# Two-layer image block: selective scans, gating, normalisation and 8-bit feed-forward

A Trainium2 kernel in raw Bass, and a series of changes to it. Each change is traced through the code, then its result is given.

The kernel runs two layers, and in each layer a `Fori` loop over `NB` = 16 images on every engine, after a `setup` that loads weights and prepares folded or quantised copies. For each image the sync engine loads `xtok`, the vector and scalar engines normalise it, and the tensor engine transposes, projects and convolves it. Six scans (`NST`) then run over 16 states and three chunks, with broadcasts in PSUM, `tensor_tensor_scan` on the vector engine and the product `hC` on GpSimd, summed back into PSUM. Most of the large buffers are views that share one SBUF `arena`, and numbered PSUM units alternate between two regions of three banks. Explicit semaphores order the engines; `v(name, n)` turns a count within one image into an absolute target by means of the per-image counts in `PER`.

## The inputs

The reference program's inputs, by name, type and shape:

~~~text
x: float32 [16, 48, 48, 96]
L0_conv_in_proj_w: float32 [384, 96]
L0_conv_conv_w: float32 [3, 3, 1, 192]
L0_conv_conv_b: float32 [192]
L0_conv_x_proj_w: float32 [4, 38, 192]
L0_conv_dt_proj_w: float32 [4, 192, 6]
L0_conv_dt_proj_b: float32 [4, 192]
L0_conv_A_log: float32 [4, 192, 16]
L0_conv_Ds: float32 [4, 192]
L0_conv_out_proj_w: float32 [96, 192]
L0_conv_e1_w: float32 [384, 192]
L0_conv_e1_b: float32 [384]
L0_conv_bn1_g: float32 [384]
L0_conv_bn1_b: float32 [384]
L0_conv_bn1_m: float32 [384]
L0_conv_bn1_v: float32 [384]
L0_conv_e2_w: float32 [3, 3, 1, 384]
L0_conv_e2_b: float32 [384]
L0_conv_bn2_g: float32 [384]
L0_conv_bn2_b: float32 [384]
L0_conv_bn2_m: float32 [384]
L0_conv_bn2_v: float32 [384]
L0_conv_e3_w: float32 [96, 384]
L0_conv_e3_b: float32 [96]
L0_conv_se1_w: float32 [48, 96]
L0_conv_se1_b: float32 [48]
L0_conv_se2_w: float32 [96, 48]
L0_conv_se2_b: float32 [96]
L0_ffn_W1: float32 [384, 96]
L0_ffn_b1: float32 [384]
L0_ffn_W2: float32 [96, 384]
L0_ffn_b2: float32 [96]
L1_conv_in_proj_w: float32 [384, 96]
L1_conv_conv_w: float32 [192, 1, 3, 3]
L1_conv_conv_b: float32 [192]
L1_conv_x_proj_w: float32 [4, 38, 192]
L1_conv_dt_proj_w: float32 [4, 192, 6]
L1_conv_dt_proj_b: float32 [4, 192]
L1_conv_A_logs: float32 [768, 16]
L1_conv_Ds: float32 [768]
L1_conv_out_norm_g: float32 [192]
L1_conv_out_norm_b: float32 [192]
L1_conv_out_proj_w: float32 [96, 192]
L1_ffn_W1: float32 [384, 96]
L1_ffn_b1: float32 [384]
L1_ffn_W2: float32 [96, 384]
L1_ffn_b2: float32 [96]
~~~

## The kernel

This version passes the check below. Parts that the changes do not touch are left out, as marked.

~~~python
from contextlib import ExitStack
import numpy as np
import concourse.bass as bass
from concourse import mybir
ALU = mybir.AluOpType
ACT = mybir.ActivationFunctionType
AX = mybir.AxisListType
F32 = mybir.dt.float32
BF16 = mybir.dt.bfloat16
F16 = mybir.dt.float16
FP8 = mybir.dt.float8e5
P = 128
NB, H, W, DM = 16, 48, 48, 96
L = H * W
TT = L // P
DIN, NS, DR = 192, 16, 6
DB = DIN - P
HID = 4 * DM
KT = HID // P
CH = 768
NC = L // CH
HALF = L // 2
SEG = 384
SEGROWS = SEG // W
PADW = W + 2
PAD = PADW * PADW
BANK = 512
NIT = NS * NC
NST = 6
PAIRS = 2
XP1 = 3 * 2 * NS + 2 * DR
XP2 = 3 * 2 * NS
COMMON = [("w_in", 448), ("w_xp1", PAIRS * 3 * XP1), ("w_xp2", PAIRS * 3 * XP2), ("w_dt", PAIRS * 3 * P),
# ... lines 34 to 43 left out
    return out, at
COLS = [columns(0), columns(1)]
WCOLS = max(COLS[0][1], COLS[1][1])
PER = {
    "x_loaded": 16, "out_stored": 16,
    "in_mean": 1, "in_scaled": 1, "in_centered": 1, "in_squared": 1, "in_var": 1, "in_vareps": 1, "in_sd": 1,
    "in_rstd": 1, "in_normed": 1,
    "ff_mean": 1, "ff_scaled": 1, "ff_centered": 1, "ff_squared": 1, "ff_var": 1, "ff_vareps": 1, "ff_sd": 1,
    "ff_rstd": 1, "ff_normed": 1,
    "unit_full": (37, 35),
    "xT_ready": 2, "pad_cleared": 1, "pad_filled": 4, "conv_tap": 9, "u_ready": 6,
    "st_hi": 8, "st_rest": 8, "st_mid": 8, "st_ready": 8,
    "pre_ready": 18, "pre_taken": 18, "sp_clamped": 18, "sp_exp": 18, "sp_ln": 18, "sp_sum": 18, "sp_w": 18,
    "sp_log1p": 18, "delta_ready": 18, "du_ready": 18,
    "c_bcast": 576, "b_bcast": 288, "c_copied": 576, "da_ready": 288, "dbu_ready": 288, "scanned": 288,
    "hc_ready": 288, "y_summed": 288, "y_full": 6, "y_taken": 6,
    "sz_ready": 4, "y_shifted": 1, "y_merged": 2, "gated": (2, 4),
    "t1_cleared": (1, 0), "t1_ready": (6, 0), "e2_tap": (27, 0), "t2_ready": (3, 0),
    "se_full": (4, 1), "se_mean": (1, 0), "se_hidden": (1, 0), "se_spread": (1, 0), "se_pre": (1, 0),
# ... lines 63 to 68 left out
def per(name, layer):
    k = PER[name]
    return k[layer] if isinstance(k, tuple) else k
def metaformer(nc, x, wpacks, consts_f, consts_b, mid, out):
    ctx = ExitStack()
    with ctx:
        sem = {n: ctx.enter_context(nc.semaphore(n)) for n in PER}
        def sb(name, shape, dt=F32):
            return ctx.enter_context(nc.sbuf_tensor(name, shape, dt))
# ... lines 78 to 101 left out
        XTOK, XT = 0, TT * DM
        U = XT + L
        Y = U + 3 * L
        DD = Y + 3 * L
        ST = DD + 4 * L
        SC = ST + 2 * L
        arena = sb("arena", [P, SC + 12 * CH])
        def view(at, n, dt=F32, rows=(0, P)):
            k = n * {F32: 4, BF16: 2, F16: 2, FP8: 1}[dt] // 4
            a = arena[rows[0]:rows[1], at:at + k]
            return a if dt == F32 else a.bitcast(dt)
        xtok = view(XTOK, TT * DM).rearrange("p (i d) -> p i d", d=DM)
        xT = view(XT, L, rows=(0, DM))
        u = [view(U + j * L, L) for j in range(3)]
        yacc = [view(Y + j * L, L) for j in range(3)]
        delta = [view(DD + k * L, L) for k in range(2)]
        du = [view(DD + (2 + k) * L, L) for k in range(2)]
        stacks = [[view(ST + p * L + k * (L // 2), L, BF16) for k in range(2)] for p in range(PAIRS)]
        dts = [view(ST + p * L, L, rows=(96, 96 + 2 * DR)) for p in range(PAIRS)]
        dA = [view(SC + k * CH, CH) for k in range(2)]
        dBu = [view(SC + (2 + k) * CH, CH) for k in range(2)]
        hs = [view(SC + (4 + k) * CH, CH) for k in range(2)]
        Csb = [view(SC + (6 + k) * CH, CH) for k in range(2)]
        hC = [view(SC + (8 + k) * CH, CH) for k in range(3)]
        sptmp = view(SC + 11 * CH, CH)
        xc = view(SC, TT * DM).rearrange("p (i d) -> p i d", d=DM)
        sq = view(SC + TT * DM, TT * DM).rearrange("p (i d) -> p i d", d=DM)
        pad = [view(DD + k * PAD, PAD).rearrange("p (r c) -> p r c", c=PADW) for k in range(2)]
        conv = view(Y, L)
        rest = [view(DD + 3 * L + k * HALF, HALF) for k in range(2)]
        sz = [view(ST + k * L, L) for k in range(2)]
        yshift = view(DD, L, rows=(0, DB))
# ... lines 134 to 146 left out
        ps = ctx.enter_context(nc.psum_tensor("ps", [P, 8 * BANK], F32))
        Y_AT, B_AT, C_AT = 0, 5 * BANK, 7 * BANK
        SMALL_AT = 6 * BANK
        def region(k):
            return (k % 2) * 3 * BANK
        def segs(k, rows=(0, P)):
            return ps[rows[0]:rows[1], region(k):region(k) + 3 * BANK].rearrange(
                "p (g x) -> p g x", x=BANK)[:, :, 0:SEG]
        def tok(k, dt=F32):
            return [ps[:, region(k) + g * BANK:region(k) + g * BANK + n * DM].rearrange(
                "p (i d) -> p i d", d=DM) for g, n in ((0, 5), (1, 4))]
        pair_b = ps[:, B_AT:B_AT + 2 * BANK].rearrange("p (g x) -> p g x", x=BANK)[:, :, 0:SEG]
        ps_c = ps[:, C_AT:C_AT + SEG]
        def halves(a):
            return a.rearrange("p (g x) -> p g x", x=SEG)
        block = ctx.enter_context(nc.Block())
        class At:
            layer, image = 0, 0
        def v(name, n):
            k = per(name, At.layer)
            base = 0 if At.layer == 0 else NB * per(name, 0)
            return At.image * k + (base + n)
        def wcol(name):
            at, n = COLS[At.layer][0][name]
            return wp[:, at:at + n]
        def hold(eng):
            eng.sem_inc(sem["passed"], 1)
        def images(eng, body):
            for layer in range(2):
                At.layer = layer
                At.image = 0
                setup(eng, layer)
                with eng.Fori(0, NB) as image:
                    At.image = image
                    body(layer)
        EPS_IN, EPS_FF, EPS_Y, EPS_BN = 1e-6, 1e-5, 1e-5, 1e-5
        SETUP = {}
        def setup(eng, layer):
            name = SETUP["engine"]
            if name == "sync":
                if layer == 1:
                    eng.wait_ge(sem["out_stored"], 16 * NB)
                eng.dma_start(wp[:, 0:COLS[layer][1]], wpacks[layer]).then_inc(sem["w_loaded"], 16)
                if layer == 0:
                    eng.dma_start(cf[:, :], consts_f).then_inc(sem["const_loaded"], 16)
                    eng.dma_start(cb[:, :], consts_b).then_inc(sem["const_loaded"], 16)
                return
            if name == "scalar":
                eng.wait_ge(sem["w_loaded"], 16 * (layer + 1))
                eng.activation(An[:, :], wcol("A_log"), ACT.Exp).then_inc(sem["A_exp"], 1)
                if layer == 0:
                    eng.wait_ge(sem["bn_eps"], 1)
                    eng.activation(folded[:, :, :], folded[:, :, :], ACT.Sqrt).then_inc(sem["bn_sd"], 1)
            if name == "vector":
                setup_vector(eng, layer)
            eng.wait_ge(sem["setup_done"], layer + 1)
            if name == "tensor":
                eng.wait_ge(sem["const_loaded"], 32)
        def setup_vector(dve, layer):
            dve.wait_ge(sem["w_loaded"], 16 * (layer + 1))
            dve.wait_ge(sem["const_loaded"], 32)
            dve.tensor_tensor(Dsum[:, :], wcol("Ds")[:, 0:3], wcol("Ds")[:, 3:6], ALU.add)
            for tap in range(9):
                dve.tensor_scalar(diag[:, tap, :], ident, wcol("conv_w")[:, 9 + tap:10 + tap], None, ALU.mult)
            dve.tensor_copy(w1q8[:, :], wcol("w1"), saturate=False)
            dve.tensor_copy(w2q8[:, :], wcol("w2"), saturate=False)
            dve.tensor_copy(b1q8[:, :], wcol("b1"), saturate=False)
            dve.tensor_copy(b2q8[:, :], wcol("b2"), saturate=False).then_inc(sem["w_rounded"], 1)
            dve.wait_ge(sem["w_rounded"], layer + 1)
            dve.tensor_copy(w1q[:, :], w1q8[:, :])
            dve.tensor_copy(w2q[:, :, :].rearrange("p k d -> p (k d)"), w2q8[:, :])
            dve.tensor_copy(b1q[:, :], b1q8[:, :])
            dve.tensor_copy(b2q[:, :], b2q8[:, :])
            if layer == 0:
                bn = [wcol(f"bn{k}").rearrange("p (q k) -> p q k", k=KT) for k in (1, 2)]
                for k in range(2):
                    i = dve.tensor_scalar(folded[:, k, :], bn[k][:, 4, :], EPS_BN, None, ALU.add)
                i.then_inc(sem["bn_eps"], 1)
                dve.wait_ge(sem["bn_sd"], 1)
                dve.reciprocal(folded[:, :, :], folded[:, :, :]).then_inc(sem["bn_step"], 1)
                dve.wait_ge(sem["bn_step"], 1)
                for k in range(2):
                    dve.tensor_tensor(fold[:, k, 0, :], folded[:, k, :], bn[k][:, 1, :], ALU.mult)
                    i = dve.tensor_tensor(fold[:, k, 1, :], bn[k][:, 0, :], bn[k][:, 3, :], ALU.subtract)
                i.then_inc(sem["bn_step"], 1)
                dve.wait_ge(sem["bn_step"], 2)
                for k in range(2):
                    i = dve.tensor_tensor(fold[:, k, 1, :], fold[:, k, 1, :], fold[:, k, 0, :], ALU.mult)
                i.then_inc(sem["bn_step"], 1)
                dve.wait_ge(sem["bn_step"], 3)
                for k in range(2):
                    dve.tensor_tensor(fold[:, k, 1, :], fold[:, k, 1, :], bn[k][:, 2, :], ALU.add)
            else:
                w_out = wcol("w_out").rearrange("p (k d) -> p k d", d=DM)
                for q, name in enumerate(("ng", "nb")):
                    for k in range(2):
                        dve.tensor_scalar(wgb[:, q, k, :], w_out[:, k, :], wcol(name)[:, k:k + 1], None, ALU.mult)
            dve.wait_ge(sem["A_exp"], layer + 1)
            dve.tensor_scalar(An[:, :], An[:, :], -1.0, None, ALU.mult).then_inc(sem["setup_done"], 1)
        @block.sync
        def _(sp):
            SETUP["engine"] = "sync"
            def body(layer):
                src, dst = (x, mid) if layer == 0 else (mid, out)
                sp.wait_ge(sem["o_ready"], v("o_ready", 0))
                hold(sp)
                sp.wait_ge(sem["out_stored"], v("out_stored", 0))
                hold(sp)
                sp.dma_start(xtok, src[image_at(), :, :, :]).then_inc(sem["x_loaded"], 16)
                sp.wait_ge(sem["o_ready"], v("o_ready", 1))
                hold(sp)
                sp.dma_start(dst[image_at(), :, :, :], xout).then_inc(sem["out_stored"], 16)
            def image_at():
                return At.image
            images(sp, body)
            sp.wait_ge(sem["out_stored"], 16 * 2 * NB)
        MEAN, VAR, SD = small[:, 0:TT], small[:, TT:2 * TT], small[:, 2 * TT:3 * TT]
        RSTD = small[:, 3 * TT:4 * TT]
        VARE = small[:, 4 * TT:5 * TT]
        MEANS = small[:, 5 * TT:6 * TT]
        def wide(stat):
            return stat.unsqueeze(2).to_broadcast([P, TT, DM])
        def ln_vector(dve, k, eps, target, **cast):
            dve.tensor_reduce(MEAN, xtok, AX.X, ALU.add).then_inc(sem[k + "_mean"], 1)
            dve.wait_ge(sem[k + "_mean"], v(k + "_mean", 1))
            dve.tensor_scalar(MEANS, MEAN, 1.0 / DM, None, ALU.mult).then_inc(sem[k + "_scaled"], 1)
            dve.wait_ge(sem[k + "_scaled"], v(k + "_scaled", 1))
            dve.tensor_tensor(xc, xtok, wide(MEANS), ALU.subtract).then_inc(sem[k + "_centered"], 1)
            dve.wait_ge(sem[k + "_squared"], v(k + "_squared", 1))
            dve.tensor_reduce(VAR, sq, AX.X, ALU.add).then_inc(sem[k + "_var"], 1)
            dve.wait_ge(sem[k + "_var"], v(k + "_var", 1))
            dve.tensor_scalar(VARE, VAR, 1.0 / DM, eps, ALU.mult, ALU.add).then_inc(sem[k + "_vareps"], 1)
            dve.wait_ge(sem[k + "_sd"], v(k + "_sd", 1))
            dve.reciprocal(RSTD, SD).then_inc(sem[k + "_rstd"], 1)
            dve.wait_ge(sem[k + "_rstd"], v(k + "_rstd", 1))
            hold(dve)
            dve.tensor_tensor(target, xc, wide(RSTD), ALU.mult, **cast).then_inc(sem[k + "_normed"], 1)
        def ln_scalar(act, k):
            act.wait_ge(sem[k + "_centered"], v(k + "_centered", 1))
# ... lines 286 to 288 left out
        def chunks(pair):
            return list(range(NC)) if pair == 0 else list(range(NC))[::-1]
# ... lines 291 to 297 left out
        U_XT, U_IN, U_CONV, U_XP, U_Z, U_TAIL = 0, 2, 6, 8, 16, 20
        U_E1, U_OUT0 = 20, 26
        U_MU, U_OUT1 = 20, 22
        U_Q = (28, 26)
        @block.tensor
        def _(pe):
# ... lines 304 to 321 left out
            def front(layer):
                pe.wait_ge(sem["o_ready"], v("o_ready", 0))
                pe.wait_ge(sem["in_normed"], v("in_normed", 1))
                for k in range(2):
                    claim(U_XT + k)
                    for i in range(9):
                        mm = pe.transpose(ps[0:DM, region(k) + i * P:region(k) + (i + 1) * P], xc[:, 9 * k + i, :], ident)
                    mm.then_inc(sem["unit_full"], 1)
                pe.wait_ge(sem["xT_ready"], v("xT_ready", 2))
                in_proj(U_IN, (0, P))
                for k in range(2):
                    claim(U_CONV + k)
                    pe.wait_ge(sem["pad_filled"], v("pad_filled", 4))
                    for g in range(3):
                        r = (3 * k + g) * SEGROWS
                        for tap in range(9):
                            dy, dx = tap // 3, tap % 3
                            mm = pe.matmul(segs(U_CONV + k)[:, g, :], diag[:, tap, :],
                                           pad[1][:, r + dy:r + dy + SEGROWS, dx:dx + W], start=(tap == 0), stop=(tap == 8))
                    mm.then_inc(sem["unit_full"], 1)
                pe.wait_ge(sem["u_ready"], v("u_ready", 6))
                for p in range(PAIRS):
                    for h in range(2):
                        for s, (name, m) in enumerate((("w_xp1", XP1), ("w_xp2", XP2))):
# ... lines 346 to 348 left out
                            for g in range(3):
                                for j in range(3):
                                    mm = pe.matmul(segs(k, (0, m))[:, g, :], w[:, p, j, :],
                                                   u[j][:, h * HALF + g * SEG:h * HALF + (g + 1) * SEG],
                                                   start=(j == 0), stop=(j == 2))
                            mm.then_inc(sem["unit_full"], 1)
            def in_proj(first, starts):
                for t, c in enumerate(starts):
                    m = P if first == U_IN or t == 0 else DB
                    for h in range(2):
                        k = first + 2 * t + h
                        claim(k)
                        for g in range(3):
                            mm = pe.matmul(segs(k, (0, m))[:, g, :], wcol("w_in")[0:DM, c:c + m],
                                           xT[:, h * HALF + g * SEG:h * HALF + (g + 1) * SEG], start=True, stop=True)
                        mm.then_inc(sem["unit_full"], 1)
            def pre_delta(s):
                p, j = s // 3, s % 3
# ... lines 367 to 369 left out
                for c in range(NC):
                    pe.wait_ge(sem["pre_taken"], v("pre_taken", 3 * s + c))
                    for g in range(2):
                        mm = pe.matmul(pair_b[:, g, :], w[96:96 + 2 * DR, p, j, :],
                                       dts[p][:, c * CH + g * SEG:c * CH + (g + 1) * SEG], start=True, stop=True)
                    mm.then_inc(sem["pre_ready"], 1)
            def spread(o, stack, j, n, at):
                return pe.matmul(o, sel[:, bass.ds(n * (2 * P) + j * DB, P)], stack[0:96, at:at + SEG], start=True, stop=True)
            def add_state(s, it, c, first, last):
                order = chunks(s // 3)
                for a, m in cuts(Y_AT + c * CH):
                    lo = c * CH + a
                    other = lo % BANK != 0 and order.index(c) > order.index(c - 1)
                    if lo % BANK == 0 and m < BANK and c + 1 < NC:
                        other = order.index(c) > order.index(c + 1)
                    mm = pe.matmul(ps[:, Y_AT + lo:Y_AT + lo + m], ident, hC[it % 3][:, a:a + m],
                                   start=first and not other, stop=last, skip_group_check=True)
                return mm
            def scan(s):
                p, j = s // 3, s % 3
                def step(n, c, it, add):
                    pe.wait_ge(sem["c_copied"], v("c_copied", 0) + it * 2)
                    spread(ps_c, stacks[p][1], j, n, c * CH).then_inc(sem["c_bcast"], 1)
                    pe.wait_ge(sem["dbu_ready"], v("dbu_ready", 0) + it)
                    spread(pair_b[:, 0, :], stacks[p][0], j, n, c * CH)
                    spread(pair_b[:, 1, :], stacks[p][0], j, n, c * CH + SEG).then_inc(sem["b_bcast"], 1)
                    if add is not None:
                        add()
                    pe.wait_ge(sem["c_copied"], v("c_copied", 0) + (it * 2 + 1))
                    spread(ps_c, stacks[p][1], j, n, c * CH + SEG).then_inc(sem["c_bcast"], 1)
                def take(it, c, k, first, last):
                    pe.wait_ge(sem["hc_ready"], v("hc_ready", 0) + (it + 1))
                    add_state(s, k, c, first, last).then_inc(sem["y_summed"], 1)
                base = NIT * s
                order = chunks(p)
                pe.wait_ge(sem["pre_taken"], v("pre_taken", 3 * s + 3))
                for k, c in enumerate(order):
                    step(0, c, base + k, None)
                pe.wait_ge(sem["y_taken"], v("y_taken", s))
                for k, c in enumerate(order):
                    step(1, c, base + 3 + k, lambda: take(base + k, c, k, True, False))
                with pe.Fori(1, NS // 2) as m:
                    for q in range(2):
                        for k, c in enumerate(order):
                            it = m * 6 + (base + 3 * q + k)
                            step(m * 2 + q, c, it, lambda: take(it + (0 - 3), c, k, False, False))
                for k, c in enumerate(order):
                    take(base + NIT - 3 + k, c, k, False, True)
            def tail(layer):
                pe.wait_ge(sem["y_taken"], v("y_taken", NST))
                in_proj(U_Z, (2 * P, 3 * P))
                if layer == 0:
                    branch()
                else:
                    norm()
                k = U_Q[layer]
                claim(k)
                pe.wait_ge(sem["xq_wide"], v("xq_wide", 1))
                pt = ps[:, region(k):region(k) + 3 * BANK].bitcast(BF16)
                for i in range(TT):
                    mm = pe.transpose(pt[0:DM, i * P:(i + 1) * P], xqb[:, i, :], ident_b)
                mm.then_inc(sem["unit_full"], 1)
                pe.wait_ge(sem["xqT_ready"], v("xqT_ready", 1))
                for t in range(KT):
                    for h in range(2):
                        k = U_Q[layer] + 1 + 2 * t + h
                        claim(k)
                        for g in range(3):
                            mm = pe.matmul(segs(k)[:, g, :], w1q[0:DM, t * P:(t + 1) * P],
                                           xqT[:, h * HALF + g * SEG:h * HALF + (g + 1) * SEG], start=True, stop=True)
                        mm.then_inc(sem["unit_full"], 1)
                pe.wait_ge(sem["h_ready"], v("h_ready", 6))
                for h in range(2):
                    k = U_Q[layer] + 7 + h
                    claim(k)
                    hold(pe)
                    for i in range(9):
                        for t in range(KT):
                            mm = pe.matmul(tok(k)[i // 5][:, i % 5, :], h8[t][:, 9 * h + i::TT], w2q[:, t, :],
                                           start=(t == 0), stop=(t == KT - 1))
                    mm.then_inc(sem["unit_full"], 1)
            def branch():
                e1 = wcol("e1").rearrange("p (k m) -> p k m", k=2)
                pe.wait_ge(sem["gated"], v("gated", 2))
                for t in range(KT):
                    for h in range(2):
                        k = U_E1 + 2 * t + h
                        claim(k)
                        for g in range(3):
                            cols = slice(h * HALF + g * SEG, h * HALF + (g + 1) * SEG)
                            pe.matmul(segs(k)[:, g, :], e1[:, 0, t * P:(t + 1) * P], yg[0][:, cols], start=True, stop=False)
                            mm = pe.matmul(segs(k)[:, g, :], e1[0:DB, 1, t * P:(t + 1) * P], yg[1][:, cols],
                                           start=False, stop=True)
                        mm.then_inc(sem["unit_full"], 1)
                e3 = wcol("e3").rearrange("p (k d) -> p k d", d=DM)
                pe.wait_ge(sem["t2_ready"], v("t2_ready", 3))
# ... lines 466 to 476 left out
                for h in range(2):
                    k = U_OUT0 + h
                    claim(k)
                    for i in range(9):
# ... lines 481 to 483 left out
                        for t in range(KT):
                            mm = pe.matmul(o, t2[t][:, 9 * h + i::TT], e3s[:, t, :], start=False, stop=(t == KT - 1))
                    mm.then_inc(sem["unit_full"], 1)
            def norm():
                pe.wait_ge(sem["y_merged"], v("y_merged", 2))
# ... lines 489 to 512 left out
            def body(layer):
                front(layer)
                for s in range(NST):
                    pre_delta(s)
                    scan(s)
                tail(layer)
            images(pe, body)
        @block.scalar
        def _(act):
            SETUP["engine"] = "scalar"
            def full(k):
                act.wait_ge(sem["unit_full"], v("unit_full", k + 1))
            def rows_of(k):
                return slice(k * (H // 2), (k + 1) * (H // 2))
            def front(layer):
# ... lines 528 to 558 left out
                for p in range(PAIRS):
                    for h in range(2):
                        for s in range(2):
# ... lines 562 to 570 left out
                            act.copy(stacks[p][s][32:64, cols], rest[n % 2][32:64, :])
                            act.copy(stacks[p][s][64:96, cols], rest[n % 2][64:96, :]).then_inc(sem["st_mid"], 1)
            def softplus(s):
                dl, e = delta[s % 2], du[s % 2]
# ... lines 575 to 579 left out
                    act.wait_ge(sem["sp_exp"], v("sp_exp", n + 1))
                    act.wait_ge(sem["delta_ready"], v("delta_ready", n))
                    act.activation(sptmp, e[:, cols], ACT.Ln, bias=1.0).then_inc(sem["sp_ln"], 1)
            def scan(s):
                p = s // 3
                dl = delta[s % 2]
                base = NIT * s
                act.wait_ge(sem["delta_ready"], v("delta_ready", 3 * s + 3))
                def step(m, q, k, c, it, first):
                    i2 = (3 * q + k) % 2
                    def copy_c(g):
                        act.wait_ge(sem["c_bcast"], v("c_bcast", 0) + (it * 2 + (g + 1)))
                        act.copy(Csb[i2][:, g * SEG:(g + 1) * SEG], ps_c).then_inc(sem["c_copied"], 1)
                    if not (first and s == 0 and q == 0 and k < 2):
                        act.wait_ge(sem["hc_ready"], v("hc_ready", 0) + (it + (1 - 2)))
                    copy_c(0)
                    if not (first and s == 0 and q == 0 and k < 2):
                        act.wait_ge(sem["scanned"], v("scanned", 0) + (it + (1 - 2)))
                    hold(act)
                    act.activation(dA[i2], dl[:, c * CH:(c + 1) * CH], ACT.Exp,
                                   scale=An[:, bass.ds(m * 2 + (s * NS + q), 1)]).then_inc(sem["da_ready"], 1)
                    copy_c(1)
                def pair_of_states(m, first):
                    for q in range(2):
                        for k, c in enumerate(chunks(p)):
                            step(m, q, k, c, m * 6 + (base + 3 * q + k), first)
# ... lines 606 to 608 left out
            def tail(layer):
                for t, m in ((0, P), (1, DB)):
                    for h in range(2):
                        k = U_Z + 2 * t + h
                        full(k)
                        act.activation(sz[t][0:m, h * HALF:(h + 1) * HALF].rearrange("p (g x) -> p g x", g=3),
                                       segs(k, (0, m)), ACT.Silu).then_inc(sem["sz_ready"], 1)
                act.wait_ge(sem["y_taken"], v("y_taken", 6))
                act.copy(yshift.rearrange("p (r c) -> p r c", c=W),
                         yacc[1][DB:P, :].rearrange("p (c r) -> p r c", r=H)).then_inc(sem["y_shifted"], 1)
# ... lines 619 to 628 left out
                hold(act)
                act.copy(xqb, xq8).then_inc(sem["xq_wide"], 1)
                k = U_Q[layer]
                full(k)
# ... lines 633 to 635 left out
                for n in range(6):
                    k = U_Q[layer] + 1 + n
                    full(k)
                    act.copy(f16[n].rearrange("p (g x) -> p g x", g=3), segs(k)).then_inc(sem["f_q16"], 1)
                for h in range(2):
                    k = U_Q[layer] + 7 + h
                    full(k)
                    act.copy(y16[:, 9 * h:9 * h + 5, :], tok(k)[0])
                    act.copy(y16[:, 9 * h + 5:9 * h + 9, :], tok(k)[1]).then_inc(sem["y_q16"], 1)
            def branch():
                act.wait_ge(sem["t1_cleared"], v("t1_cleared", 1))
                for t in range(KT):
                    for h in range(2):
                        k = U_E1 + 2 * t + h
                        full(k)
                        for g in range(3):
                            r = 1 + h * (H // 2) + g * SEGROWS
                            i = act.activation(t1[t][:, r:r + SEGROWS, 1:1 + W],
                                               segs(k)[:, g, :].rearrange("p (r c) -> p r c", c=W), ACT.Relu,
                                               bias=fold[:, 0, 1, t:t + 1], scale=fold[:, 0, 0, t:t + 1])
                        i.then_inc(sem["t1_ready"], 1)
                for t in range(KT):
                    act.wait_ge(sem["e2_tap"], v("e2_tap", 9 * t + 9))
                    act.activation(t2[t], t2[t], ACT.Relu, bias=fold[:, 1, 1, t:t + 1], scale=fold[:, 1, 0, t:t + 1],
                                   accum_out=se[:, t:t + 1]).then_inc(sem["t2_ready"], 1)
                act.wait_ge(sem["se_full"], v("se_full", 1))
                act.activation(se[0:DM, 4:5], ps[0:DM, SMALL_AT:SMALL_AT + 1], ACT.Identity,
                               bias=wcol("e3_b")[0:DM, :], scale=1.0 / L).then_inc(sem["se_mean"], 1)
                act.wait_ge(sem["se_full"], v("se_full", 2))
                act.activation(se[0:DM // 2, 5:6], ps[0:DM // 2, SMALL_AT + 8:SMALL_AT + 9], ACT.Relu,
                               bias=wcol("se1_b")[0:DM // 2, :]).then_inc(sem["se_hidden"], 1)
                act.wait_ge(sem["se_pre"], v("se_pre", 1))
                act.activation(se_row[:, :], se_row[:, :], ACT.Sigmoid).then_inc(sem["se_row"], 1)
            def body(layer):
                front(layer)
                nc.scalar.preload_act_table_set("natural_log_exp_and_others")
                for s in range(NST):
                    softplus(s)
                    scan(s)
                tail(layer)
            images(act, body)
        @block.vector
        def _(dve):
            SETUP["engine"] = "vector"
            def full(k):
                dve.wait_ge(sem["unit_full"], v("unit_full", k + 1))
            def front(layer):
                dve.wait_ge(sem["o_ready"], v("o_ready", 0))
# ... lines 684 to 713 left out
            def softplus(s):
                p, j = s // 3, s % 3
                dl, e = delta[s % 2], du[s % 2]
                for c in range(NC):
# ... lines 718 to 720 left out
                    dve.tensor_scalar(halves(dl[:, cols]), pair_b, wcol("b_dt")[:, s:s + 1], None, ALU.add)\
                        .then_inc(sem["pre_taken"], 1)
                    dve.wait_ge(sem["pre_taken"], v("pre_taken", n + 1))
                    dve.tensor_scalar(e[:, cols], dl[:, cols], 40.0, None, ALU.min).then_inc(sem["sp_clamped"], 1)
                for c in range(NC):
# ... lines 726 to 733 left out
                    dve.wait_ge(sem["delta_ready"], v("delta_ready", n + 1))
                    dve.tensor_tensor(e[:, cols], dl[:, cols], u[j][:, cols], ALU.mult).then_inc(sem["du_ready"], 1)
            def scan(s):
                p = s // 3
                base = NIT * s
                back = -1 if p else 1
                dve.wait_ge(sem["du_ready"], v("du_ready", 3 * s + 3))
                def step(q, k, c, it, first):
                    i2 = (3 * q + k) % 2
                    if not (first and s == 0 and q == 0 and k < 2):
                        dve.wait_ge(sem["scanned"], it + (1 - 2))
                    dve.wait_ge(sem["b_bcast"], it + 1)
                    dve.tensor_tensor(halves(dBu[i2]), pair_b, halves(du[s % 2][:, c * CH:(c + 1) * CH]), ALU.mult)\
                        .then_inc(sem["dbu_ready"], 1)
                    dve.wait_ge(sem["da_ready"], it + 1)
                    if not (first and s == 0 and q == 0 and k < 2):
                        dve.wait_ge(sem["hc_ready"], it + (1 - 2))
                    if k > 0:
                        dve.wait_ge(sem["scanned"], it)
                    dve.wait_ge(sem["dbu_ready"], it + 1)
                    last = hs[1 - i2][:, CH - 1:CH] if p == 0 else hs[1 - i2][:, 0:1]
                    dve.tensor_tensor_scan(hs[i2][:, ::back], dA[i2][:, ::back], dBu[i2][:, ::back],
                                           0.0 if k == 0 else last, ALU.mult, ALU.add).then_inc(sem["scanned"], 1)
                def pair_of_states(m, first):
                    for q in range(2):
                        for k, c in enumerate(chunks(p)):
                            step(q, k, c, v("b_bcast", 0) + (m * 6 + (base + 3 * q + k)), first)
                pair_of_states(0, True)
                with dve.Fori(1, NS // 2) as m:
                    pair_of_states(m, False)
            def take_y(s):
# ... lines 765 to 769 left out
                else:
                    i = dve.tensor_tensor(yacc[j], yacc[j], ps[:, Y_AT:Y_AT + L], ALU.add)
                i.then_inc(sem["y_taken"], 1)
            def tail(layer):
                dve.wait_ge(sem["y_taken"], v("y_taken", 6))
                dve.tensor_tensor(yacc[0].rearrange("p (r c) -> p r c", c=W), yacc[0].rearrange("p (r c) -> p r c", c=W),
                                  yacc[2].rearrange("p (c r) -> p r c", r=H), ALU.add).then_inc(sem["y_merged"], 1)
                dve.wait_ge(sem["y_shifted"], v("y_shifted", 1))
                dve.tensor_tensor(yg[1], yg[1], yshift, ALU.add).then_inc(sem["y_merged"], 1)
                dve.wait_ge(sem["y_merged"], v("y_merged", 2))
                if layer == 0:
                    branch()
                else:
                    norm()
                ln_vector(dve, "ff", EPS_FF, xq8, saturate=False)
                for n in range(6):
                    cols = slice((n % 2) * HALF, (n % 2 + 1) * HALF)
                    dve.wait_ge(sem["f_q16"], v("f_q16", n + 1))
                    dve.tensor_scalar(f16[n], f16[n], b1q[:, n // 2:n // 2 + 1], None, ALU.add).then_inc(sem["f_b16"], 1)
                    dve.wait_ge(sem["f_b16"], v("f_b16", n + 1))
                    hold(dve)
                    dve.tensor_scalar(h8[n // 2][:, cols], f16[n], 0.0, None, ALU.max, saturate=False).then_inc(sem["h_ready"], 1)
                dve.wait_ge(sem["y_q16"], v("y_q16", 2))
                dve.tensor_tensor(y16, y16, b2q[:, :].unsqueeze(1).to_broadcast([P, TT, DM]), ALU.add).then_inc(sem["y_b16"], 1)
                dve.wait_ge(sem["y_b16"], v("y_b16", 1))
                dve.tensor_tensor(xout, xtok, y16, ALU.add).then_inc(sem["o_ready"], 1)
            def branch():
                dve.wait_ge(sem["sz_ready"], v("sz_ready", 4))
                for t in range(2):
                    dve.tensor_tensor(yg[t], yg[t], sz[t][0:(P, DB)[t], :], ALU.mult).then_inc(sem["gated"], 1)
                for t in range(KT):
                    dve.wait_ge(sem["t1_ready"], v("t1_ready", 2 * t + 2))
                    depthwise(t1[t], wcol("e2")[:, 9 * t:9 * t + 9], t2[t], "e2_tap", 9 * t)
                dve.wait_ge(sem["se_hidden"], v("se_hidden", 1))
                dve.tensor_copy(se_b[0:DM // 2, :], se[0:DM // 2, 5:6].to_broadcast([DM // 2, P])).then_inc(sem["se_spread"], 1)
                dve.wait_ge(sem["se_full"], v("se_full", 4))
                dve.tensor_tensor(se_row[:, :], ps[:, SMALL_AT + 16:SMALL_AT + 16 + DM], wcol("se2_row"), ALU.add)\
                    .then_inc(sem["se_pre"], 1)
                dve.wait_ge(sem["se_row"], v("se_row", 1))
                dve.tensor_tensor(e3s, wcol("e3").rearrange("p (k d) -> p k d", d=DM),
                                  se_row[:, :].unsqueeze(1).to_broadcast([P, KT, DM]), ALU.mult).then_inc(sem["e3_scaled"], 1)
                dve.tensor_tensor(e3bias, wcol("e3_row"), se_row[:, :], ALU.mult).then_inc(sem["e3_scaled"], 1)
                dve.wait_ge(sem["e3_scaled"], v("e3_scaled", 2))
                dve.tensor_tensor(xtok, xtok, e3bias.unsqueeze(1).to_broadcast([P, TT, DM]), ALU.add)\
                    .then_inc(sem["x_biased"], 1)
                dve.wait_ge(sem["x_biased"], v("x_biased", 1))
                for h in range(2):
                    full(U_OUT0 + h)
                    for o, n, g in ((9 * h, 5, 0), (9 * h + 5, 4, 1)):
                        i = dve.tensor_tensor(xtok[:, o:o + n, :], tok(U_OUT0 + h)[g], xtok[:, o:o + n, :], ALU.add)
                    i.then_inc(sem["x1_ready"], 1)
                dve.wait_ge(sem["x1_ready"], v("x1_ready", 2))
            def norm():
# ... lines 823 to 830 left out
                for t in range(2):
                    dve.tensor_tensor(yg[t], yg[t], sz[t][0:(P, DB)[t], :], ALU.mult).then_inc(sem["gated"], 2)
                dve.wait_ge(sem["se_full"], v("se_full", 1))
                dve.tensor_scalar(VARE, ps[:, SMALL_AT:SMALL_AT + TT], EPS_Y, None, ALU.add).then_inc(sem["yvar_eps"], 1)
# ... lines 835 to 837 left out
                for h in range(2):
# ... lines 839 to 841 left out
                    for o, n, g in parts:
                        r = RSTD[:, o:o + n].unsqueeze(2).to_broadcast([P, n, DM])
                        dve.tensor_tensor(xout[:, o:o + n, :], tok(ka)[g], r, ALU.mult).then_inc(sem["o_scaled"], 1)
                    full(kb)
                    dve.wait_ge(sem["o_scaled"], v("o_scaled", 2 * h + 2))
# ... lines 847 to 854 left out
            def body(layer):
                front(layer)
                for s in range(NST):
                    softplus(s)
                    scan(s)
                    take_y(s)
                tail(layer)
            images(dve, body)
        @block.gpsimd
        def _(pool):
            SETUP["engine"] = "gpsimd"
            def scan(s):
                base = NIT * s
                def step(q, k, it, first):
                    i2 = (3 * q + k) % 2
                    if not (first and s == 0 and q == 0):
                        pool.wait_ge(sem["y_summed"], v("y_summed", 0) + (it + (1 - 3)))
                    pool.wait_ge(sem["c_copied"], v("c_copied", 0) + (it * 2 + 2))
                    pool.wait_ge(sem["scanned"], v("scanned", 0) + (it + 1))
                    pool.tensor_tensor(hC[k], hs[i2], Csb[i2], ALU.mult).then_inc(sem["hc_ready"], 1)
                def pair_of_states(m, first):
                    for q in range(2):
                        for k in range(NC):
                            step(q, k, m * 6 + (base + 3 * q + k), first)
                pair_of_states(0, True)
                with pool.Fori(1, NS // 2) as m:
                    pair_of_states(m, False)
            def softplus(s):
                e = du[s % 2]
                for c in range(NC):
                    n = 3 * s + c
                    pool.wait_ge(sem["sp_ln"], v("sp_ln", n + 1))
                    pool.tensor_tensor(sptmp, sptmp, e[:, c * CH:(c + 1) * CH], ALU.add).then_inc(sem["sp_sum"], 1)
            def body(layer):
                pool.wait_ge(sem["o_ready"], v("o_ready", 0))
                hold(pool)
                pool.memset(arena[:, DD:DD + 2 * PAD], 0.0).then_inc(sem["pad_cleared"], 1)
                for s in range(NST):
                    softplus(s)
                    scan(s)
                if layer == 0:
                    pool.wait_ge(sem["gated"], v("gated", 2))
                    hold(pool)
                    pool.memset(arena[:, DD:DD + KT * PAD], 0.0).then_inc(sem["t1_cleared"], 1)
            images(pool, body)
def _rows(a, n=P):
    out = np.zeros((n,) + a.shape[1:], a.dtype)
    out[:a.shape[0]] = a
    return out
def _tiles(a):
    return np.stack([a[:P], np.concatenate([a[P:], a[P:]])], axis=1)
# ... lines 906 to 911 left out
def _cols(a):
    return a.reshape(KT, P).T
def _pack(layer, g):
# ... lines 915 to 940 left out
    A = g("A_log" if layer == 0 else "A_logs").reshape(4, DIN, NS)
    parts = {
# ... lines 943 to 945 left out
        "w2": g("W2").T.reshape(KT, P, DM).transpose(1, 0, 2), "b2": np.tile(g("b2"), (P, 1)),
    }
    if layer == 0:
        bn = lambda k: np.stack([_cols(g(n)) for n in (f"e{k}_b", f"bn{k}_g", f"bn{k}_b", f"bn{k}_m", f"bn{k}_v")], axis=1)
        parts |= {
            "e1": _tiles(g("e1_w").T), "bn1": bn(1), "e2": g("e2_w").reshape(9, KT, P).transpose(2, 1, 0), "bn2": bn(2),
            "e3": g("e3_w").T.reshape(KT, P, DM).transpose(1, 0, 2), "e3_b": g("e3_b")[:, None],
            "e3_row": np.tile(g("e3_b"), (P, 1)), "se1": g("se1_w").T, "se1_b": g("se1_b")[:, None],
            "se2": g("se2_w").T, "se2_row": np.tile(g("se2_b"), (P, 1)),
        }
    else:
        parts |= {"ng": _tiles(g("out_norm_g")), "nb": _tiles(g("out_norm_b"))}
    out = np.zeros((P, COLS[layer][1]), f)
    for name, (at, n) in COLS[layer][0].items():
        a = parts[name].reshape(parts[name].shape[0], -1)
        out[:a.shape[0], at:at + n] = a
    return out
def _constants():
    import ml_dtypes
    cf = np.concatenate([np.eye(P), np.full((P, P), 1.0 / DIN)], axis=1).astype(np.float32)
    sel = np.zeros((P, NS, 2, P))
    for part in range(3):
        for h in range(2):
            for n in range(NS):
                sel[(2 * part + h) * NS + n, n, h, :] = 1.0
    cb = np.concatenate([sel.reshape(P, -1), np.eye(P)], axis=1).astype(ml_dtypes.bfloat16)
    return cf, cb
def kernel(**inputs):
    import concourse.bacc as _bacc
    from concourse.bass_utils import run_bass_kernel_spmd as _run
    def getter(layer):
        def g(name):
            key = f"L{layer}_ffn_{name}" if name in ("W1", "b1", "W2", "b2") else f"L{layer}_conv_{name}"
            return np.asarray(inputs[key])
        return g
    cf, cb = _constants()
    arrays = {"x": np.ascontiguousarray(inputs["x"]), "w0": _pack(0, getter(0)), "w1": _pack(1, getter(1)), "cf": cf, "cb": cb}
    nc = _bacc.Bacc("TRN2", target_bir_lowering=False, num_devices=1)
    ap = {n: nc.dram_tensor(n, a.shape, mybir.dt.from_np(a.dtype), kind="ExternalInput").ap() for n, a in arrays.items()}
    mid = nc.dram_tensor("mid", (NB, P, TT, DM), F32, kind="Internal").ap()
    out = nc.dram_tensor("out", (NB, H, W, DM), F32, kind="ExternalOutput").ap()
    by_position = lambda a: a.rearrange("b h w d -> b (h w) d").rearrange("b (p i) d -> b p i d", i=TT)
    metaformer(nc, by_position(ap["x"]), [ap["w0"], ap["w1"]], ap["cf"], ap["cb"], mid, by_position(out))
    r = _run(nc, [arrays], core_ids=[0])
    return r.results[0]["out"]
~~~

## The check

Each version is built for the chip and then run in the instruction-level simulator with its race detector on. The run must end, and the outputs must be finite and agree with the reference within bounds. A version can fail by a data race (a PSUM bank conflict among them), a semaphore race, a deadlock, NaN or inf, wrong values, a read of memory that it has not written, or a refusal by the build. The simulator fills memory that was never written with NaN and refuses most reads of bytes that still belong to an earlier tile.

## Change 1, to the kernel above

~~~diff
--- before.py
+++ after.py
@@ -189,8 +189,7 @@
                 eng.dma_start(wp[:, 0:COLS[layer][1]], wpacks[layer]).then_inc(sem["w_loaded"], 16)
                 if layer == 0:
                     eng.dma_start(cf[:, :], consts_f).then_inc(sem["const_loaded"], 16)
-                    eng.dma_start(cb[:, :], consts_b).then_inc(sem["const_loaded"], 16)
-                return
+                    eng.dma_start(arena[:, 0:2 * NS * P + P], consts_b).then_inc(sem["const_loaded"], 16)
             if name == "scalar":
                 eng.wait_ge(sem["w_loaded"], 16 * (layer + 1))
                 eng.activation(An[:, :], wcol("A_log"), ACT.Exp).then_inc(sem["A_exp"], 1)
@@ -205,6 +204,8 @@
         def setup_vector(dve, layer):
             dve.wait_ge(sem["w_loaded"], 16 * (layer + 1))
             dve.wait_ge(sem["const_loaded"], 32)
+            if layer == 0:
+                dve.tensor_copy(cb[:, :], arena[:, 0:2 * NS * P + P])
             dve.tensor_tensor(Dsum[:, :], wcol("Ds")[:, 0:3], wcol("Ds")[:, 3:6], ALU.add)
             for tap in range(9):
                 dve.tensor_scalar(diag[:, tap, :], ident, wcol("conv_w")[:, 9 + tap:10 + tap], None, ALU.mult)
@@ -961,14 +962,13 @@
         out[:a.shape[0], at:at + n] = a
     return out
 def _constants():
-    import ml_dtypes
     cf = np.concatenate([np.eye(P), np.full((P, P), 1.0 / DIN)], axis=1).astype(np.float32)
     sel = np.zeros((P, NS, 2, P))
     for part in range(3):
         for h in range(2):
             for n in range(NS):
                 sel[(2 * part + h) * NS + n, n, h, :] = 1.0
-    cb = np.concatenate([sel.reshape(P, -1), np.eye(P)], axis=1).astype(ml_dtypes.bfloat16)
+    cb = np.concatenate([sel.reshape(P, -1), np.eye(P)], axis=1).astype(np.float32)
     return cf, cb
 def kernel(**inputs):
     import concourse.bacc as _bacc
~~~

The change supplies `consts_b` as float32, stages it in `arena`, has the vector engine copy it into `cb` during layer 0 setup, and drops the early `return` from the sync branch of `setup`. Two things are to be checked: whether the first load into `xtok` starts only after the copy has read `arena`, and whether `cb` is completely written before the tensor engine reads `sel` or `ident_b`.

The staged block is `2 * NS * P + P` = 4224 columns of `arena`, so it lies under `xtok` (columns 0 to 1727), `xT` and the start of `u`. The vector engine's copy stands behind `dve.wait_ge(sem["const_loaded"], 32)`. The two constant loads add 16 each, so 32 means that both have landed. Without `return`, the sync engine issues its loads and falls through to `eng.wait_ge(sem["setup_done"], layer + 1)`. The `An` multiply that ends `setup_vector` raises `setup_done`, and it sits behind the copy in a queue that the Trainium skill's PSUM page calls strict FIFO. The first load into `xtok` therefore follows the read. The multiply needs `w_loaded`, `const_loaded`, `bn_sd` and `A_exp`, which rest on loads already issued, so the new wait closes no circle.

The tensor engine passes the same `setup_done` wait before its body, so `sel` and `ident_b` are read after the copy has filled all 4224 columns of `cb`. The constants are zeros and ones, which the conversion from float32 keeps exact.

Verdict: it passes the check.

Result: the version passed the check.

## Change 2, to the kernel above

~~~diff
--- before.py
+++ after.py
@@ -170,7 +170,7 @@
             at, n = COLS[At.layer][0][name]
             return wp[:, at:at + n]
         def hold(eng):
-            eng.sem_inc(sem["passed"], 1)
+            eng.wait_ge(sem["setup_done"], 1)
         def images(eng, body):
             for layer in range(2):
                 At.layer = layer
@@ -249,7 +249,6 @@
             def body(layer):
                 src, dst = (x, mid) if layer == 0 else (mid, out)
                 sp.wait_ge(sem["o_ready"], v("o_ready", 0))
-                hold(sp)
                 sp.wait_ge(sem["out_stored"], v("out_stored", 0))
                 hold(sp)
                 sp.dma_start(xtok, src[image_at(), :, :, :]).then_inc(sem["x_loaded"], 16)
~~~

The change makes `hold` wait for `setup_done` to reach 1 instead of incrementing `passed`, and removes one of the sync engine's calls to it. Two things are to be checked: whether `setup_done` can reach 1 without any instruction that stands behind a `hold`, and whether the load into `xtok` still starts only after both the `o_ready` and `out_stored` waits are met.

`setup_done` is raised by the `An` multiply that ends `setup_vector`. The steps before it wait for `w_loaded`, `const_loaded`, `w_rounded`, `bn_sd`, `bn_step` and `A_exp`. The sync engine issues the weight and constant loads in `setup`, before its `body` and so before its first `hold`. The scalar engine raises `A_exp` and `bn_sd` in `setup` as well, and neither `setup` nor `setup_vector` calls `hold`. The semaphore reaches 1 without help from anything behind a `hold`. The four other engines have passed `eng.wait_ge(sem["setup_done"], layer + 1)` before their bodies, so there the new wait is met at once, in layer 1 too, where the count is 2.

On the sync engine the waits for `o_ready` and `out_stored` both remain ahead of the `dma_start` into `xtok`, with the new wait behind them. The Trainium skill's DMA page says that a DMA's semaphore waits happen on the issuing sequencer before dispatch. The removed call stood between two waits and carried no condition, so the load is dispatched only when both targets, plus `setup_done`, are met.

Verdict: it passes the check.

Result: the version passed the check.

## Change 3, to the kernel above

~~~diff
--- before.py
+++ after.py
@@ -50,7 +50,7 @@
     "in_rstd": 1, "in_normed": 1,
     "ff_mean": 1, "ff_scaled": 1, "ff_centered": 1, "ff_squared": 1, "ff_var": 1, "ff_vareps": 1, "ff_sd": 1,
     "ff_rstd": 1, "ff_normed": 1,
-    "unit_full": (37, 35),
+    "unit_full": (37, 33),
     "xT_ready": 2, "pad_cleared": 1, "pad_filled": 4, "conv_tap": 9, "u_ready": 6,
     "st_hi": 8, "st_rest": 8, "st_mid": 8, "st_ready": 8,
     "pre_ready": 18, "pre_taken": 18, "sp_clamped": 18, "sp_exp": 18, "sp_ln": 18, "sp_sum": 18, "sp_w": 18,
~~~

The change lowers the layer 1 entry of `unit_full` in `PER` from 35 to 33 and leaves the instructions that increment the semaphore alone. Two things are to be checked: whether the tensor engine increments `unit_full` exactly 33 times per layer 1 image, and whether each `full(k)` wait in later layer 1 images is met only after that image's unit `k` is written.

In layer 1 the units are numbered without gaps. `front` fills 2 + 4 + 2 + 8 = 16, `U_Z` brings 4, `U_MU` = 20 and `U_OUT1` = 22 lead up to `U_Q[1]` = 26, and the quantised part adds 1 + 6 + 2. The last is unit 34, so one image raises `unit_full` 35 times. `PER` now says 33.

Layer 0 leaves 16 * 37 = 592, and image 0 of layer 1 leaves 592 + 35 = 627. In image 1, `full(0)` asks for 592 + 33 + 1 = 626 and `full(1)` for 627. Both are met before the tensor engine has transposed anything for that image. The copy from unit 0 that fills `xT` and raises `xT_ready` is thus free to read banks 0 to 2, of which banks 0 and 1 still hold unit 34, since `region(34)` is 0 too. Meanwhile the tensor engine waits for `in_normed` and then transposes into `ps[0:DM, region(k) + i * P:region(k) + (i + 1) * P]`, from bank 0 on, with no order against that read. The Trainium skill's PSUM page forbids two engines on one bank and quadrant at once.

Verdict: it fails with a data race.

Result: the version failed with a data race.

~~~text
PsumBankConflict: PSUM bank conflict (core 0): PE WRITE(ps) and the earlier Activation READ(ps) both use PSUM bank 0, partitions 0-31, and nothing orders them: the earlier instruction is Activation instruction #16798 and engine PE is only synchronized with Activation instructions through #16797. Two engines may not access one 2048-byte PSUM bank within the same 32-partition quadrant at the same time, reads included and whether or not their bytes overlap (here partitions 0-95 on Activation and 0-95 on PE): the bank is one single-ported RAM per partition and the hardware does not arbitrate. On trn2 the NEFF runs to completion and NRT reports TRAINIUM_NC_ERROR_TYPE_PSUM_COLLISION (NRT_EXEC_COMPLETED_WITH_ERR, code 1004), a colliding read can return corrupted data and a colliding Activation or DVE write is mostly dropped; measured for every pairing of a PE write, an Activation read or write and a DVE read or write in one block, clean across quadrants and across banks. Order the two with a semaphore wait, or put them on different banks. (neuron-cc's scheduler fences such pairs, in a pass concourse does not run; Tile serializes the accesses to each PSUM bank.)
[cut]
~~~

## Change 4, on top of change 1

~~~diff
--- before.py
+++ after.py
@@ -204,8 +204,6 @@
         def setup_vector(dve, layer):
             dve.wait_ge(sem["w_loaded"], 16 * (layer + 1))
             dve.wait_ge(sem["const_loaded"], 32)
-            if layer == 0:
-                dve.tensor_copy(cb[:, :], arena[:, 0:2 * NS * P + P])
             dve.tensor_tensor(Dsum[:, :], wcol("Ds")[:, 0:3], wcol("Ds")[:, 3:6], ALU.add)
             for tap in range(9):
                 dve.tensor_scalar(diag[:, tap, :], ident, wcol("conv_w")[:, 9 + tap:10 + tap], None, ALU.mult)
~~~

The change removes the vector engine's layer 0 copy from `arena` into `cb`, while the load of `consts_b` still goes to `arena`. Two things are to be checked: whether `cb` is written with the constants before `spread` and the `ident_b` transposes read it, and whether the load of `consts_b` into `arena` has finished before the load into `xtok` reuses those columns.

In the version it starts from, `consts_b` is loaded into `arena[:, 0:2 * NS * P + P]`, and the vector engine's `tensor_copy` carries those 4224 columns into `cb`. The change deletes the copy and keeps the load's destination, so the constants stay in `arena` and `cb` remains a tensor that has only been allocated. `spread` takes `sel[:, bass.ds(n * (2 * P) + j * DB, P)]` as a matmul operand, the selector part of these constants. The waits in front of it, `pre_taken` at 3 and `c_copied` at 0 in the first scan, concern other buffers and supply no data for `cb`.

The load itself is well ordered. `setup_vector` waits for `const_loaded` at 32, both loads complete, before the `An` multiply raises `setup_done`, and the sync engine waits for `setup_done` before it loads `xtok`. That load then overwrites columns 0 to 1727, where part of the constants lay.

The first `spread` of layer 0, image 0, scan 0 therefore reads constants that were never written; the `ident_b` transposes in `tail` would come later.

Verdict: it reads memory that it has not written, or goes out of bounds.

Result: the version read memory that it had not written, or went out of bounds.

~~~text
RuntimeError: Attempt to read data for sbuf tensor consts_b (id: 8) accessed memory that's uninitialized
~~~
